# A change to a kernel

A Trainium2 kernel in Tile. Each change is traced through the code before it is run; then its result is given, and at the end why.

## The inputs

From the reference program:

~~~python
kernel_name = 'mk_hybrid_d2_jaxref_r8_9a4760'
~~~

The reference program's inputs, by name, type and shape:

~~~text
L0_attn_a_x: float32 [2, 512, 512]
L0_attn_a_Wq_d: float32 [512, 12]
L0_attn_a_bq_d: float32 [12]
L0_attn_a_W_qk: float32 [12, 128]
L0_attn_a_b_qk: float32 [128]
L0_attn_a_Wkv_d: float32 [512, 4]
L0_attn_a_bkv_d: float32 [4]
L0_attn_a_Wv_u: float32 [4, 512]
L0_attn_a_bv_u: float32 [512]
L0_attn_a_Wo: float32 [512, 512]
L0_attn_a_bo: float32 [512]
L0_attn_b_Wq: float32 [4096, 512]
L0_attn_b_Wkr: float32 [512, 512]
L0_attn_b_Wdk: float32 [512, 512]
L0_attn_b_Wupk: float32 [512, 512]
L0_attn_b_Wupv: float32 [1024, 512]
L0_attn_b_Wo: float32 [512, 4096]
L0_ffn_weight: float32 [512, 512]
L0_ffn_bias: float32 [512]
L0_ffn_lora_A: float32 [3, 16, 512]
L0_ffn_lora_B: float32 [3, 512, 16]
L0_ffn_lora_start_indices: int32 [4]
L1_attn_a_wq_a: float32 [192, 512]
L1_attn_a_q_norm_w: float32 [192]
L1_attn_a_wq_b: float32 [6144, 192]
L1_attn_a_wkv_a: float32 [128, 512]
L1_attn_a_kv_norm_w: float32 [64]
L1_attn_a_wkv_b: float32 [8192, 64]
L1_attn_a_wo: float32 [512, 4096]
L1_attn_b_qkv_w: float32 [512, 1536]
L1_attn_b_qkv_b: float32 [1536]
L1_attn_b_out_w: float32 [512, 512]
L1_attn_b_out_b: float32 [512]
L1_ffn_W_base: float32 [512, 512]
L1_ffn_b_base: float32 [512]
L1_ffn_W_router: float32 [8, 512]
L1_ffn_A: float32 [8, 16, 512]
L1_ffn_B: float32 [8, 512, 16]
~~~

## The kernel

This version passes the check below.

~~~python
from contextlib import ExitStack
import numpy as np
import concourse.bass as bass
import concourse.tile as tile
from concourse import mybir
from concourse._compat import with_exitstack
from concourse.masks import make_identity
F32 = mybir.dt.float32
I32 = mybir.dt.int32
AF = mybir.ActivationFunctionType
ALU = mybir.AluOpType
AX = mybir.AxisListType
B, S, D = 2, 512, 512
P = 128
NT = S // P
KC = D // P
NTILES = B * NT
H = 32
class Block:
    def __init__(self, ctx, tc, x, out):
        nc = self.nc = tc.nc
        self.tc = tc
        self.out = out
        pool = lambda name, bufs, **kw: ctx.enter_context(tc.tile_pool(name=name, bufs=bufs, **kw))
        self.const = pool("const", 1)
        self.w = pool("w", 2)
        self.work = pool("work", 2)
        self.small = pool("small", 6)
        self.psum = pool("psum", 2, space=bass.MemoryType.PSUM)
        self.x = []
        for t in range(NTILES):
            xt = self.const.tile([P, D], F32, tag=f"x{t}", name=f"x{t}")
            nc.sync.dma_start(out=xt, in_=x[t])
            self.x.append(xt)
        self.xT = [
            self.const.tile([P, KC, S], F32, tag=f"xT{b}", name=f"xT{b}") for b in range(B)
        ]
        self.ident = self.const.tile([P, P], F32, tag="ident", name="ident")
        make_identity(nc, self.ident)
        self.mhalf = self.const.tile([P, 1], F32, tag="mhalf", name="mhalf")
        nc.gpsimd.memset(self.mhalf, -0.5)
        self.masks = {}
        for name, value, width in (("where", -1e30, P), ("add", -66504.0, S)):
            m = self.const.tile([P, width], F32, tag=f"mask_{name}", name=f"mask_{name}")
            nc.gpsimd.memset(m, 0.0)
            nc.gpsimd.affine_select(
                out=m, in_=m, compare_op=ALU.is_ge, fill=value, base=0,
                pattern=[[-1, width]], channel_multiplier=1,
            )
            self.masks[name] = m
    def load(self, src, shape, tag, bufs=None, dtype=F32):
        t = self.w.tile(shape, dtype, tag=tag, name=tag, bufs=bufs)
        self.nc.sync.dma_start(out=t, in_=src)
        return t
    def load_row(self, src, width, tag, parts=P, dtype=F32):
        t = self.w.tile([parts, width], dtype, tag=tag, name=tag, bufs=1)
        self.nc.sync.dma_start(out=t, in_=src.broadcast_to([parts, width]))
        return t
    def bank(self, tag, bufs):
        return self.psum.tile([P, 512], F32, tag=tag, name=tag, bufs=bufs)
    def proj(self):
        return self.bank("pj", 2)
    def tr(self):
        return self.bank("tp", 2)
    def sc(self):
        return self.bank("sc", 3)
    def av(self):
        return self.bank("av", 1)
    def sm(self, width, tag):
        return self.small.tile([P, width], F32, tag=tag, name=tag)
    def chain(self, out, pairs):
        for i, (lhsT, rhs) in enumerate(pairs):
            self.nc.tensor.matmul(out, lhsT, rhs, start=(i == 0), stop=(i == len(pairs) - 1))
    def layernorm(self, t):
        nc = self.nc
        stats = self.sm(6, "ln_stats")
        nc.vector.bn_stats(stats, self.x[t])
        mv = self.sm(2, "ln_mv")
        nc.vector.bn_aggr(mv, stats)
        rstd = self.inv_sqrt(mv[:, 1:2], 1.0, 1e-5)
        xn = self.work.tile([P, D], F32, tag="xn", name="xn")
        nc.vector.tensor_scalar(xn, self.x[t], mv[:, 0:1], rstd, ALU.subtract, ALU.mult)
        tp = self.tr()
        for c in range(KC):
            nc.tensor.transpose(tp[:, bass.ts(c, P)], xn[:, bass.ts(c, P)], self.ident)
        nc.scalar.copy(
            self.xT[t // NT][:, :, bass.ts(t % NT, P)], tp.rearrange("p (c q) -> p c q", c=KC)
        )
    def inv_sqrt(self, v, scale, eps):
        ve = self.sm(1, "ve")
        self.nc.vector.tensor_scalar(ve, v, scale, eps, ALU.mult, ALU.add)
        r = self.sm(1, "rstd")
        self.nc.gpsimd.tensor_tensor(r, ve, self.mhalf, ALU.pow)
        return r
    def layernorm_all(self):
        for t in range(NTILES):
            self.layernorm(t)
    def add_bias(self, bias):
        for t in range(NTILES):
            self.nc.gpsimd.tensor_tensor(self.x[t], self.x[t], bias, ALU.add)
    def add_to_x(self, t, ps):
        self.nc.vector.tensor_tensor(self.x[t], ps, self.x[t], ALU.add)
    def softmax(self, qk, mask):
        nc = self.nc
        probs = self.work.tile([P, NT, S], F32, tag="probs", name="probs")
        for qt in range(NT):
            kv = (qt + 1) * P if mask == "where" else S
            ps = self.sc()
            lhsT, rhs = qk(qt, kv)
            nc.tensor.matmul(ps[:, :kv], lhsT, rhs, start=True, stop=True)
            if mask:
                part = ps[:, qt * P : kv]
                nc.vector.tensor_tensor(part, part, self.masks[mask][:, : kv - qt * P], ALU.add)
            nmax = self.sm(1, "nmax")
            nc.vector.tensor_reduce(nmax, ps[:, :kv], AX.X, ALU.max, negate=True)
            total = self.sm(1, "total")
            row = probs[:, qt, :kv]
            nc.scalar.activation(row, ps[:, :kv], AF.Exp, bias=nmax, scale=1.0, accum_out=total)
            inv = self.sm(1, "inv")
            nc.vector.reciprocal(inv, total)
            nc.gpsimd.tensor_scalar(row, row, inv, 1.0, ALU.mult, ALU.mult)
        return probs
    def attend(self, probs, values, out, causal, first=True, last=True):
        nc = self.nc
        pT = self.work.tile([P, NT, S], F32, tag="pT", name="pT")
        for kc in range(NT):
            q0 = kc if causal else 0
            tp = self.tr()
            for qt in range(q0, NT):
                nc.tensor.transpose(
                    tp[:, bass.ts(qt, P)], probs[:, qt, bass.ts(kc, P)], self.ident
                )
            copy = nc.scalar.copy if kc % 2 else nc.vector.tensor_copy
            copy(pT[:, kc, q0 * P :], tp[:, q0 * P :])
        for kc in range(NT):
            q0 = kc * P if causal else 0
            nc.tensor.matmul(
                out[:, q0:],
                values(kc),
                pT[:, kc, q0:],
                start=(first and kc == 0),
                stop=(last and kc == NT - 1),
            )
    @staticmethod
    def run_units(units):
        prev, hook = None, None
        for front, back, after in units:
            state = front()
            if hook:
                hook()
            hook = None
            if prev:
                prev[0](prev[1])
                hook = prev[2]
            prev = (back, state, after)
        if hook:
            hook()
        prev[0](prev[1])
        if prev[2]:
            prev[2]()
def attn_latent_small(k, a):
    nc, tc = k.nc, k.tc
    with ExitStack() as ctx:
        lp = ctx.enter_context(tc.tile_pool(name="a", bufs=2))
        one = lambda shape, tag: lp.tile(shape, F32, tag=tag, name=tag, bufs=1)
        wqd = k.load(a["a_wqd"], [P, KC, P], "w3", 6)
        wkvd = k.load(a["a_wkvd"], [P, KC, P], "w3", 6)
        wqk = k.load(a["a_wqk"], [P, 2, P], "a_wqk", 1)
        bqd = k.load(a["a_bqd"], [P, 1], "a_bqd", 1)
        bqk = k.load(a["a_bqk"], [P, 8], "a_bqk", 1)
        bkvc = k.load(a["a_bkvc"], [P, 1], "a_bkvc", 1)
        bkvr = k.load_row(a["a_bkvr"], 4, "a_bkvr")
        wvT = k.load(a["a_wvT"], [P, KC, 4], "a_wvT", 1)
        own = k.load(a["c_own"], [P, KC, H], "c_own", 1)
        bvu = k.load(a["a_bvu"], [P, KC], "a_bvu", 1)
        wo = k.load(a["a_wo"], [P, KC, D], "w8", 5)
        bo = k.load_row(a["a_bo"], D, "bias")
        spare = 4
        nm = []
        for i in range(3):
            m = one([P, NT, P], f"nm{i}")
            nc.gpsimd.memset(m, 0.0)
            nm.append(m)
        keys, qs, vals = [], [], []
        def prepare(b):
            for t in range(NT):
                k.layernorm(b * NT + t)
            xT = k.xT[b]
            ps = k.proj()
            k.chain(ps, [(wkvd[:, c], xT[:, c]) for c in range(KC)])
            ck = one([P, S], f"keys{b}")
            nc.vector.tensor_scalar(ck, ps, bkvc, None, ALU.add)
            keys.append(ck)
            ps = k.proj()
            k.chain(ps, [(wqd[:, c], xT[:, c]) for c in range(KC)])
            cq = one([P, S], "raw")
            nc.vector.tensor_scalar(cq, ps, bqd, None, ALU.add)
            q = one([P, 8, S], f"qs{b}")
            for t in range(8):
                g = t % 4
                rows = slice(32 * g, 32 * g + 32)
                ps = k.sc()
                nc.tensor.matmul(ps, wqk[rows, t // 4], cq[rows], start=True, stop=True)
                nc.vector.tensor_scalar(q[:, t], ps, bqk[:, t : t + 1], 0.5, ALU.add, ALU.mult)
            qs.append(q)
            vk = one([P, NT, 4, 32], f"vals{b}")
            nc.gpsimd.memset(vk, 0.0)
            for i in range(4):
                nc.gpsimd.memset(vk[:, :, i, 5 * i + 4 : 5 * i + 5], 1.0)
            ps = k.proj()
            for t in range(NT):
                k.chain(
                    ps[:, 4 * t : 4 * t + 4],
                    [(xT[:, c, bass.ts(t, P)], wkvd[:, c, 0:4]) for c in range(KC)],
                )
            for i in range(4):
                nc.vector.tensor_tensor(
                    vk[:, :, i, 5 * i : 5 * i + 4],
                    ps[:, : 4 * NT].rearrange("p (t d) -> p t d", d=4),
                    bkvr.unsqueeze(1).broadcast_to([P, NT, 4]),
                    ALU.add,
                )
            vals.append(vk)
        for b in range(B):
            prepare(b)
        wv_diag = one([P, KC, H, 4], "wv_diag")
        nc.vector.tensor_tensor(
            wv_diag,
            own.unsqueeze(3).broadcast_to([P, KC, H, 4]),
            wvT.unsqueeze(2).broadcast_to([P, KC, H, 4]),
            ALU.mult,
        )
        ps = k.proj()
        k.chain(ps, [(wv_diag[:, c].rearrange("p h d -> p (h d)"), wo[:, c]) for c in range(KC)])
        folded = one([P, D], "folded")
        nc.vector.tensor_copy(folded, ps)
        bv_rep = one([P, KC, P], "wv_diag")
        nc.vector.tensor_copy(bv_rep, bvu.unsqueeze(2).broadcast_to([P, KC, P]))
        ps = k.proj()
        k.chain(ps, [(bv_rep[:, c], wo[:, c]) for c in range(KC)])
        bias = one([P, D], "bias_all")
        nc.vector.tensor_tensor(bias, ps, bo, ALU.add)
        k.add_bias(bias)
        quartets = [(b, half, i) for b in range(B) for half in range(2) for i in range(4)]
        qm, probs, accs, ctxs = {}, {}, {}, {}
        rows = [slice(32 * g, 32 * g + 32) for g in range(4)]
        def scores(u, qt):
            b, half, i = quartets[u]
            q = qs[b][:, 4 * half + i]
            for g in range(4):
                ps = k.sc()
                nc.tensor.matmul(
                    ps, q[rows[g], bass.ts(qt, P)], keys[b][rows[g]], start=True, stop=True
                )
                at = 32 * g + spare
                nc.vector.tensor_reduce(
                    nm[u % 3][:, qt, at : at + 1], ps, AX.X, ALU.max, negate=True
                )
        def maxima(u):
            b, half, i = quartets[u]
            tp = k.tr()
            for qt in range(NT):
                nc.tensor.transpose(tp[:, bass.ts(qt, P)], nm[u % 3][:, qt], k.ident)
            t = lp.tile([P, S], F32, tag="qm", name="qm")
            nc.vector.tensor_tensor(t, tp, qs[b][:, 4 * half + i], ALU.add)
            qm[u] = t
        def transposed(u, kc):
            b, half, i = quartets[u]
            pt = k.work.tile([P, 4, S], F32, tag=("probs", "pT")[kc % 2], name="pt")
            probs[u, kc] = pt
            for g in range(4):
                ps = k.proj() if g % 2 else k.tr()
                nc.tensor.matmul(
                    ps, keys[b][rows[g], bass.ts(kc, P)], qm[u][rows[g]], start=True, stop=True
                )
                nc.scalar.activation(pt[:, g], ps, AF.Exp)
        def values(u, kc):
            b, half, i = quartets[u]
            if (i, kc) == (0, 0):
                accs[b, half] = k.av()
            acc = accs[b, half]
            pt = probs.pop((u, kc))
            for g in range(4):
                nc.tensor.matmul(
                    acc[rows[g]],
                    vals[b][:, kc, i],
                    pt[:, g],
                    start=((i, kc) == (0, 0)),
                    stop=((i, kc) == (3, NT - 1)),
                )
            if (i, kc) == (3, NT - 1):
                divide(b, half, acc)
        def divide(b, half, acc):
            raw = one([P, S], "raw")
            nc.scalar.copy(raw, acc)
            tp = k.tr()
            for qt in range(NT):
                nc.tensor.transpose(tp[:, bass.ts(qt, P)], raw[:, bass.ts(qt, P)], k.ident)
            part = tp.rearrange("p (n s) -> p n s", s=32)[:, :, 0:20].rearrange(
                "p n (i e) -> p n i e", e=5
            )
            inv = k.small.tile([P, 16, 4], F32, tag="inv_all", name="inv_all")
            nc.vector.reciprocal(inv, part[:, :, :, 4])
            if half == 0:
                ctxs[b] = one([P, 2, 16, 4, 4], "ctx")
            nc.vector.tensor_tensor(
                ctxs[b][:, half],
                part[:, :, :, 0:4],
                inv.unsqueeze(3).broadcast_to([P, 16, 4, 4]),
                ALU.mult,
            )
            if half == 1:
                project(b)
        def project(b):
            view = ctxs[b].rearrange("p e (t g) i d -> p t e (g i d)", g=4)
            flat = one([P, NT, P], "flat")
            nc.gpsimd.tensor_copy(flat.rearrange("p t (e f) -> p t e f", e=2), view)
            tp = k.tr()
            for t in range(NT):
                nc.tensor.transpose(tp[:, bass.ts(t, P)], flat[:, t], k.ident)
            ctxT = one([P, S], "ctxT")
            nc.scalar.copy(ctxT, tp)
            for t in range(NT):
                ps = k.proj()
                nc.tensor.matmul(ps, ctxT[:, bass.ts(t, P)], folded, start=True, stop=True)
                k.add_to_x(b * NT + t, ps)
        n = 4 * len(quartets)
        for s in range(n + 7):
            u, j = divmod(s - 5, 4)
            if j == 0 and 0 <= u < len(quartets):
                maxima(u)
            if s < n:
                scores(*divmod(s, 4))
            if 0 <= s - 6 < n:
                transposed(*divmod(s - 6, 4))
            if 0 <= s - 7 < n:
                values(*divmod(s - 7, 4))
def ffn_lora(k, a):
    nc, tc = k.nc, k.tc
    with ExitStack() as ctx:
        lp = ctx.enter_context(tc.tile_pool(name="f0", bufs=2))
        w = k.load(a["f0_w"], [P, KC, D], "w8", 5)
        la = k.load(a["f0_a"], [P, KC, 48], "w3", 6)
        lb = k.load(a["f0_b"], [48, D], "w3", 6)
        bias = k.load_row(a["f0_bias"], D, "bias")
        starts = k.load_row(a["f0_starts"], 4, "f0_starts", parts=48, dtype=I32)
        rows = k.load(a["c_lora"], [48, 3], "c_lora", 1)
        startf = lp.tile([48, 4], F32, tag="startf", name="startf")
        nc.vector.tensor_copy(startf, starts)
        coef = lp.tile([48, B], F32, tag="coef", name="coef")
        for b in range(B):
            c = lp.tile([48, 4], F32, tag="le", name="le")
            nc.vector.tensor_scalar(c, startf, float(b), None, ALU.is_le)
            r = lp.tile([48, 3], F32, tag="rank", name="rank")
            both = lp.tile([48, 2], F32, tag="both", name="both")
            nc.vector.tensor_tensor(both, c[:, 1:3], c[:, 2:4], ALU.mult)
            nc.vector.tensor_tensor(r[:, 0:2], c[:, 1:3], both, ALU.subtract)
            nc.vector.tensor_copy(r[:, 2:3], both[:, 1:2])
            nc.vector.tensor_tensor(r, r, rows, ALU.mult)
            nc.vector.tensor_reduce(coef[:, b : b + 1], r, AX.X, ALU.add)
        k.layernorm_all()
        k.add_bias(bias)
        for b in range(B):
            xT = k.xT[b]
            ps = k.proj()
            k.chain(ps[:48], [(la[:, c], xT[:, c]) for c in range(KC)])
            h = lp.tile([48, S], F32, tag="h", name="h")
            nc.vector.tensor_scalar(h, ps[:48], coef[:, b : b + 1], None, ALU.mult)
            for t in range(NT):
                cols = bass.ts(t, P)
                ps = k.sc()
                k.chain(ps, [(xT[:, c, cols], w[:, c]) for c in range(KC)] + [(h[:, cols], lb)])
                k.add_to_x(b * NT + t, ps)
def attn_gqa(k, a):
    nc, tc = k.nc, k.tc
    G, J = 8, 4
    with ExitStack() as ctx:
        lp = ctx.enter_context(tc.tile_pool(name="b", bufs=2))
        one = lambda shape, tag: lp.tile(shape, F32, tag=tag, name=tag, bufs=1)
        wdk = k.load(a["b_wdk"], [P, KC, D], "w8", 5)
        tables = {}
        for n in ("cosq", "sinq", "cosk", "sink"):
            tables[n] = one([P, S], n)
            nc.sync.dma_start(out=tables[n], in_=a["c_b_" + n])
        def load(g):
            return dict(
                wq=k.load(a["b_wq"][g], [P, KC, J * P], "w8", 5),
                wo=k.load(a["b_wo"][g], [P, J, D], "w8", 5),
                wkr=k.load(a["b_wkr"][g], [P, KC, P], "w3", 6),
                wupk=k.load(a["b_wupk"][g], [P, KC, P], "w3", 6),
                wupv=k.load(a["b_wupv"][g], [P, KC, P], "w3", 6),
            )
        w = load(0)
        k.layernorm_all()
        ckvT = []
        for b in range(B):
            ck = one([P, KC, S], f"ckvT{b}")
            for m in range(KC):
                ps = k.proj()
                k.chain(ps, [(wdk[:, c, bass.ts(m, P)], k.xT[b][:, c]) for c in range(KC)])
                nc.scalar.copy(ck[:, m], ps)
            ckvT.append(ck)
        def rope(ps, kind, out):
            cos, sin = tables["cos" + kind], tables["sin" + kind]
            t1 = lp.tile([P, S], F32, tag="t1", name="t1")
            t2 = lp.tile([P, S], F32, tag="t2", name="t2")
            nc.vector.tensor_tensor(t1, ps, cos, ALU.mult)
            nc.vector.tensor_tensor(t2[0:64], ps[64:128], sin[64:128], ALU.mult)
            nc.vector.tensor_tensor(t2[64:128], ps[0:64], sin[0:64], ALU.mult)
            nc.gpsimd.tensor_tensor(out, t1, t2, ALU.add)
        def prepare(w):
            kT, v = [], []
            for b in range(B):
                ps = k.proj()
                k.chain(
                    ps,
                    [(w["wkr"][:, c], k.xT[b][:, c]) for c in range(KC)]
                    + [(w["wupk"][:, c], ckvT[b][:, c]) for c in range(KC)],
                )
                kt = lp.tile([P, S], F32, tag=f"kT{b}", name=f"kT{b}")
                rope(ps, "k", kt)
                kT.append(kt)
                ps = k.proj()
                for t in range(NT):
                    k.chain(
                        ps[:, bass.ts(t, P)],
                        [(ckvT[b][:, c, bass.ts(t, P)], w["wupv"][:, c]) for c in range(KC)],
                    )
                vt = lp.tile([P, NT, P], F32, tag=f"v{b}", name=f"v{b}")
                nc.scalar.copy(vt.rearrange("p t d -> p (t d)"), ps)
                v.append(vt)
            return kT, v
        ctxs = {}
        def unit(w, kT, v, g, b, j):
            def front():
                ps = k.proj()
                k.chain(ps, [(w["wq"][:, c, bass.ts(j, P)], k.xT[b][:, c]) for c in range(KC)])
                q = lp.tile([P, S], F32, tag="q", name="q")
                rope(ps, "q", q)
                return k.softmax(lambda qt, kv: (q[:, bass.ts(qt, P)], kT[b][:, :kv]), "where")
            def back(probs):
                if j == 0:
                    ctxs[b] = lp.tile([P, J, S], F32, tag="ctxT", name="ctxT")
                av = k.av()
                k.attend(probs, lambda kc: v[b][:, kc], av, True)
                nc.scalar.copy(ctxs[b][:, j], av)
            def after():
                for t in range(NT):
                    ps = k.proj()
                    k.chain(ps, [(ctxs[b][:, i, bass.ts(t, P)], w["wo"][:, i]) for i in range(J)])
                    k.add_to_x(b * NT + t, ps)
            return front, back, after if j == J - 1 else None
        def units():
            nonlocal w
            for g in range(G):
                now = w
                if g + 1 < G:
                    w = load(g + 1)
                kT, v = prepare(now)
                for b in range(B):
                    for j in range(J):
                        yield unit(now, kT, v, g, b, j)
        k.run_units(units())
def attn_mla(k, a):
    nc, tc = k.nc, k.tc
    G, J = 8, 4
    QL, KL = 192, 64
    scale = float(1.0 / np.sqrt(np.float32(192)))
    with ExitStack() as ctx:
        lp = ctx.enter_context(tc.tile_pool(name="m", bufs=2))
        one = lambda shape, tag: lp.tile(shape, F32, tag=tag, name=tag, bufs=1)
        wa = k.load(a["m_wa"], [P, KC, QL + KL + 64], "w8", 5)
        nw = k.load_row(a["m_nw"], QL + KL, "m_nw")
        cosq, sinq = one([P, S], "cosq"), one([P, S], "sinq")
        nc.sync.dma_start(out=cosq[64:128], in_=a["c_m_cosq"])
        nc.sync.dma_start(out=sinq[64:128], in_=a["c_m_sinq"])
        cosk, sink = one([P, NT, 32], "cosk"), one([P, NT, 32], "sink")
        nc.sync.dma_start(out=cosk, in_=a["c_m_cosk"])
        nc.sync.dma_start(out=sink, in_=a["c_m_sink"])
        def load(g):
            w = dict(
                qn=k.load(a["m_wqn"][g], [P, J, QL], "w3", 6),
                wk=k.load(a["m_wk"][g], [P, J, KL], "w3", 6),
                wv=k.load(a["m_wv"][g], [P, J, KL], "w3", 6),
                wo=k.load(a["m_wo"][g], [P, J, D], "w8", 5),
                q0=lp.tile([P, J, P], F32, tag="q0", name="q0"),
                q1=lp.tile([64, J, P], F32, tag="q1", name="q1"),
            )
            nc.sync.dma_start(out=w["q0"][:, :, 64:128], in_=a["m_wpe0"][g])
            nc.sync.dma_start(out=w["q1"][:, :, 64:128], in_=a["m_wpe1"][g])
            return w
        w = load(0)
        k.layernorm_all()
        lat0 = [one([P, S], f"lat0_{b}") for b in range(B)]
        lat1 = [one([64, S], f"lat1_{b}") for b in range(B)]
        kT = [one([P, S], f"kT{b}") for b in range(B)]
        vals = [one([P, NT, KL], f"vals{b}") for b in range(B)]
        for t in range(NTILES):
            b, tt = divmod(t, NT)
            cols = bass.ts(tt, P)
            ps = k.proj()
            k.chain(ps[:, :320], [(k.xT[b][:, c, cols], wa[:, c]) for c in range(KC)])
            y = lp.tile([P, 320], F32, tag="y", name="y")
            for lo, hi in ((0, QL), (QL, QL + KL)):
                junk = lp.tile([P, QL], F32, tag="junk", name="junk")
                ss = k.sm(1, "ss")
                nc.scalar.activation(junk[:, : hi - lo], ps[:, lo:hi], AF.Square, accum_out=ss)
                r = k.inv_sqrt(ss, 1.0 / (hi - lo), 1e-6)
                nc.vector.scalar_tensor_tensor(
                    y[:, lo:hi], ps[:, lo:hi], r, nw[:, lo:hi], ALU.mult, ALU.mult
                )
            nc.vector.tensor_copy(vals[b][:, tt], y[:, QL : QL + KL])
            x1, x2 = ps[:, 256:288], ps[:, 288:320]
            co, si = cosk[:, tt], sink[:, tt]
            t1 = lp.tile([P, 4, 32], F32, tag="kr", name="kr")
            nc.vector.tensor_tensor(t1[:, 0], x1, co, ALU.mult)
            nc.vector.tensor_tensor(t1[:, 1], x2, si, ALU.mult)
            nc.vector.tensor_tensor(t1[:, 2], x1, si, ALU.mult)
            nc.vector.tensor_tensor(t1[:, 3], x2, co, ALU.mult)
            nc.vector.tensor_tensor(y[:, 256:288], t1[:, 0], t1[:, 1], ALU.subtract)
            nc.vector.tensor_tensor(y[:, 288:320], t1[:, 2], t1[:, 3], ALU.add)
            tp = k.tr()
            nc.tensor.transpose(tp[:, 0:P], y[:, 0:128], k.ident)
            nc.tensor.transpose(tp[:64, P : 2 * P], y[:, 128:192], k.ident)
            nc.tensor.transpose(tp[:, 2 * P : 3 * P], y[:, 192:320], k.ident)
            nc.scalar.copy(lat0[b][:, cols], tp[:, 0:P])
            nc.scalar.copy(lat1[b][:, cols], tp[:64, P : 2 * P])
            nc.scalar.copy(kT[b][:, cols], tp[:, 2 * P : 3 * P])
        def prepare(w):
            ps = k.proj()
            for j in range(J):
                nc.tensor.matmul(
                    ps[:, bass.ts(j, KL)], w["qn"][:, j, 0:P], w["wk"][:, j], start=True, stop=True
                )
            nc.vector.tensor_copy(
                w["q0"][:, :, 0:KL], ps[:, : J * KL].rearrange("p (j c) -> p j c", j=J)
            )
            ps = k.proj()
            for j in range(J):
                nc.tensor.matmul(
                    ps[:64, bass.ts(j, KL)], w["qn"][:, j, P:QL], w["wk"][:, j], start=True, stop=True
                )
            nc.vector.tensor_copy(
                w["q1"][:, :, 0:KL], ps[:64, : J * KL].rearrange("p (j c) -> p j c", j=J)
            )
            m = lp.tile([P, J // 2, D], F32, tag="fold", name="fold")
            for pair in range(J // 2):
                ps = k.proj()
                for e in range(2):
                    j = 2 * pair + e
                    nc.tensor.matmul(
                        ps[64 * e : 64 * e + 64], w["wv"][:, j], w["wo"][:, j], start=True, stop=True
                    )
                nc.scalar.copy(m[:, pair], ps)
            return m
        accs, ctxs = {}, {}
        def unit(w, m, b, j):
            pair, e = divmod(j, 2)
            def front():
                ps = k.proj()
                k.chain(ps, [(w["q0"][:, j], lat0[b]), (w["q1"][:, j], lat1[b])])
                q = lp.tile([P, S], F32, tag="q", name="q")
                t1 = lp.tile([P, S], F32, tag="t1", name="t1")
                t2 = lp.tile([P, S], F32, tag="t2", name="t2")
                nc.scalar.mul(q[0:64], ps[0:64], scale)
                pe = slice(64, 128)
                nc.vector.tensor_tensor(t1[pe], ps[pe], cosq[pe], ALU.mult)
                nc.vector.tensor_tensor(t2[64:96], ps[96:128], sinq[96:128], ALU.mult)
                nc.vector.tensor_tensor(t2[96:128], ps[64:96], sinq[64:96], ALU.mult)
                nc.gpsimd.tensor_tensor(q[pe], t1[pe], t2[pe], ALU.add)
                return k.softmax(lambda qt, kv: (q[:, bass.ts(qt, P)], kT[b][:, :kv]), "where")
            def back(probs):
                if j == 0:
                    ctxs[b] = lp.tile([P, J // 2, S], F32, tag="ctxT", name="ctxT")
                if e == 0:
                    accs[b] = k.av()
                k.attend(
                    probs, lambda kc: vals[b][:, kc], accs[b][64 * e : 64 * e + 64], True
                )
                if e == 1:
                    nc.scalar.copy(ctxs[b][:, pair], accs[b])
            def after():
                for t in range(NT):
                    ps = k.proj()
                    k.chain(ps, [(ctxs[b][:, i, bass.ts(t, P)], m[:, i]) for i in range(J // 2)])
                    k.add_to_x(b * NT + t, ps)
            return front, back, after if j == J - 1 else None
        def units():
            nonlocal w
            for g in range(G):
                now = w
                if g + 1 < G:
                    w = load(g + 1)
                m = prepare(now)
                for b in range(B):
                    for j in range(J):
                        yield unit(now, m, b, j)
        k.run_units(units())
def ffn_moe(k, a, last=False):
    nc, tc = k.nc, k.tc
    E, R = 8, 16
    with ExitStack() as ctx:
        lp = ctx.enter_context(tc.tile_pool(name="f1", bufs=3))
        w = k.load(a["f1_w"], [P, KC, D], "w8", 5)
        war = k.load(a["f1_ar"], [P, KC, E * R + E], "w3", 6)
        wb = k.load(a["f1_b"], [P, D], "w3", 6)
        bias = k.load_row(a["f1_bias"], D, "bias")
        order = k.load_row(a["c_order"], E, "c_order")
        k.layernorm_all()
        k.add_bias(bias)
        def best(p, name):
            top = k.sm(1, name)
            nc.vector.tensor_reduce(top, p, AX.X, ALU.max)
            cand = lp.tile([P, E], F32, tag="cand", name="cand")
            nc.vector.scalar_tensor_tensor(cand, p, top, order, ALU.is_equal, ALU.mult)
            first = k.sm(1, "first")
            nc.vector.tensor_reduce(first, cand, AX.X, ALU.max)
            hot = lp.tile([P, E], F32, tag="hot" + name, name="hot" + name)
            nc.vector.tensor_scalar(hot, cand, first, None, ALU.is_equal)
            return top, hot
        def front(t):
            b, cols = t // NT, bass.ts(t % NT, P)
            ps = k.proj()
            k.chain(ps[:, : E * R + E], [(k.xT[b][:, c, cols], war[:, c]) for c in range(KC)])
            logits = ps[:, E * R : E * R + E]
            nmax = k.sm(1, "nmax")
            nc.vector.tensor_reduce(nmax, logits, AX.X, ALU.max, negate=True)
            p = lp.tile([P, E], F32, tag="p", name="p")
            nc.scalar.activation(p, logits, AF.Exp, bias=nmax, scale=1.0)
            p1, hot1 = best(p, "p1")
            rest = lp.tile([P, E], F32, tag="rest", name="rest")
            nc.vector.scalar_tensor_tensor(rest, hot1, -2.0, p, ALU.mult, ALU.add)
            p2, hot2 = best(rest, "p2")
            both = k.sm(1, "both")
            nc.vector.tensor_tensor(both, p1, p2, ALU.add)
            inv = k.sm(1, "inv")
            nc.vector.reciprocal(inv, both)
            c1 = lp.tile([P, E], F32, tag="c1", name="c1")
            nc.vector.tensor_scalar(c1, hot1, p1, None, ALU.mult)
            c2 = lp.tile([P, E], F32, tag="c2", name="c2")
            nc.vector.scalar_tensor_tensor(c2, hot2, p2, c1, ALU.mult, ALU.add)
            comb = lp.tile([P, E], F32, tag="comb", name="comb")
            nc.vector.tensor_scalar(comb, c2, inv, 2.0, ALU.mult, ALU.mult)
            hw = lp.tile([P, E, R], F32, tag="hw", name="hw")
            nc.vector.tensor_tensor(
                hw,
                ps[:, : E * R].rearrange("p (e r) -> p e r", e=E),
                comb.unsqueeze(2).broadcast_to([P, E, R]),
                ALU.mult,
            )
            return hw
        def back(t, hw):
            b, cols = t // NT, bass.ts(t % NT, P)
            tp = k.tr()
            nc.tensor.transpose(tp[:, :P], hw.rearrange("p e r -> p (e r)"), k.ident)
            hT = lp.tile([P, P], F32, tag="hT", name="hT")
            nc.scalar.copy(hT, tp[:, :P])
            ps = k.sc()
            k.chain(ps, [(k.xT[b][:, c, cols], w[:, c]) for c in range(KC)] + [(hT, wb)])
            k.add_to_x(t, ps)
            if last:
                nc.sync.dma_start(out=k.out[t], in_=k.x[t])
        prev = None
        for t in range(NTILES):
            hw = front(t)
            if prev is not None:
                back(*prev)
            prev = (t, hw)
        back(*prev)
def attn_mha(k, a):
    nc, tc = k.nc, k.tc
    T = 4
    scale = 0.25
    with ExitStack() as ctx:
        lp = ctx.enter_context(tc.tile_pool(name="h", bufs=2))
        one = lambda shape, tag: lp.tile(shape, F32, tag=tag, name=tag, bufs=1)
        wq = k.load(a["h_wq"], [P, KC, D], "w8", 5)
        wk = k.load(a["h_wk"], [P, KC, D], "w8", 5)
        wv = k.load(a["h_wv"], [P, KC, D], "w8", 5)
        wo = k.load(a["h_wo"], [P, T, D], "w8", 5)
        bq = k.load(a["h_bq"], [P, T], "h_bq", 1)
        bk = k.load(a["h_bk"], [P, T], "h_bk", 1)
        bv = k.load_row(a["h_bv"], D, "h_bv")
        bo = k.load_row(a["h_bo"], D, "bias")
        turn = k.load(a["c_turn"], [P, P], "w3", 6)
        parity = k.load(a["c_parity"], [P, 2], "c_parity", 1)
        tables = {}
        for n in ("cos", "sin"):
            tables[n] = one([P, S], n)
            nc.sync.dma_start(out=tables[n], in_=a["c_h_" + n])
        k.layernorm_all()
        k.add_bias(bo)
        def rotated(b, w, bias, tt, out):
            ps = k.proj()
            k.chain(ps, [(w[:, c, bass.ts(tt, P)], k.xT[b][:, c]) for c in range(KC)])
            y = lp.tile([P, S], F32, tag="y", name="y")
            nc.scalar.activation(y, ps, AF.Identity, bias=bias[:, tt : tt + 1], scale=1.0)
            ps = k.proj()
            nc.tensor.matmul(ps, turn, y, start=True, stop=True)
            t2 = lp.tile([P, S], F32, tag="t2", name="t2")
            nc.vector.tensor_tensor(t2, ps, tables["sin"], ALU.mult)
            nc.gpsimd.tensor_tensor(out, y, tables["cos"], ALU.mult)
            nc.gpsimd.tensor_tensor(out, out, t2, ALU.add)
        def values(b):
            v = lp.tile([P, NT, H, 32], F32, tag="v", name="v")
            nc.gpsimd.memset(v, 0.0)
            for t in range(NT):
                ps = k.proj()
                k.chain(ps, [(k.xT[b][:, c, bass.ts(t, P)], wv[:, c]) for c in range(KC)])
                for e in range(2):
                    pick = lambda z: z.rearrange("p (n e d) -> p n e d", e=2, d=16)[:, :, e]
                    nc.vector.tensor_tensor(
                        v[:, t].rearrange("p (n e) s -> p n e s", e=2)[:, :, e, 16 * e : 16 * e + 16],
                        pick(ps),
                        pick(bv),
                        ALU.add,
                    )
            return v
        def heads(b, tt):
            q = lp.tile([P, S], F32, tag="q", name="q")
            rotated(b, wq, bq, tt, q)
            kr = lp.tile([P, S], F32, tag="kr", name="kr")
            rotated(b, wk, bk, tt, kr)
            kk = lp.tile([P, 2, S], F32, tag="kk", name="kk")
            for e in range(2):
                nc.gpsimd.tensor_scalar(
                    kk[:, e], kr, parity[:, e : e + 1], scale, ALU.mult, ALU.mult
                )
            return q, kk
        accs, ctxs = {}, {}
        def unit(b, tt, n, q, kk, v):
            g, e = divmod(n, 2)
            rows = slice(32 * g, 32 * g + 32)
            def front():
                return k.softmax(
                    lambda qt, kv: (q[rows, bass.ts(qt, P)], kk[rows, e, :kv]), "add"
                )
            def back(probs):
                if tt == 0 and n == 0:
                    ctxs[b] = one([P, T, S], "ctxT")
                if n == 0:
                    accs[b] = k.av()
                k.attend(
                    probs,
                    lambda kc: v[:, kc, 8 * tt + n],
                    accs[b][rows],
                    False,
                    first=(e == 0),
                    last=(e == 1),
                )
                if n == 7:
                    nc.scalar.copy(ctxs[b][:, tt], accs[b])
            def after():
                for t in range(NT):
                    ps = k.proj()
                    k.chain(ps, [(ctxs[b][:, i, bass.ts(t, P)], wo[:, i]) for i in range(T)])
                    k.add_to_x(b * NT + t, ps)
            return front, back, after if (tt, n) == (T - 1, 7) else None
        def units():
            for b in range(B):
                v = values(b)
                for tt in range(T):
                    q, kk = heads(b, tt)
                    for n in range(8):
                        yield unit(b, tt, n, q, kk, v)
        k.run_units(units())
@with_exitstack
def kernel_body(ctx: ExitStack, tc: tile.TileContext, a: dict, out: bass.AP):
    k = Block(ctx, tc, a["x"], out)
    attn_latent_small(k, a)
    ffn_lora(k, a)
    attn_gqa(k, a)
    ffn_lora(k, a)
    attn_mla(k, a)
    ffn_moe(k, a)
    attn_mha(k, a)
    ffn_moe(k, a, last=True)
def _kmajor(w):
    return w.reshape(-1, P, w.shape[-1]).transpose(1, 0, 2)
def _constants():
    p = np.arange(P)
    f = np.float32
    c = {}
    c["c_own"] = (
        np.arange(H)[None, None, :] == (np.arange(KC)[None, :, None] * 8 + p[:, None, None] // 16)
    ).astype(f)
    c["c_lora"] = (np.arange(48)[:, None] // 16 == np.arange(3)).astype(f)
    c["c_order"] = (8.0 - np.arange(8, dtype=f))[None, :]
    c["c_parity"] = ((p[:, None] // 16) % 2 == np.arange(2)).astype(f)
    turn = np.zeros((P, P), f)
    for m in range(P):
        if m % 16 < 8:
            turn[m + 8, m] = -1.0
        else:
            turn[m - 8, m] = 1.0
    c["c_turn"] = turn
    pos = np.arange(S, dtype=f)
    inv = (1.0 / 10000.0 ** (np.arange(0, 128, 2, dtype=f) / f(128))).astype(f)
    ang = np.outer(pos, inv).astype(f)
    cos = np.concatenate([np.cos(ang), np.cos(ang)], -1).T
    sin = np.concatenate([np.sin(ang), -np.sin(ang)], -1).T
    scale = f(1.0) / np.sqrt(f(128))
    rot = (np.arange(64) < 32)[:, None]
    rot = np.concatenate([rot, rot])
    c["c_b_cosq"], c["c_b_sinq"] = cos * scale, sin * scale
    c["c_b_cosk"], c["c_b_sink"] = np.where(rot, cos, f(1)), np.where(rot, sin, f(0))
    inv = (1.0 / 10000.0 ** (np.arange(0, 64, 2, dtype=f) / f(64))).astype(f)
    ang = np.outer(pos, inv).astype(f)
    cos, sin = np.cos(ang), np.sin(ang)
    scale = f(1.0) / np.sqrt(f(192))
    c["c_m_cosq"] = np.concatenate([cos, cos], -1).T * scale
    c["c_m_sinq"] = np.concatenate([sin, -sin], -1).T * scale
    c["c_m_cosk"] = cos.reshape(NT, P, 32).transpose(1, 0, 2)
    c["c_m_sink"] = sin.reshape(NT, P, 32).transpose(1, 0, 2)
    inv = (1.0 / 10000.0 ** (np.arange(0, 8, dtype=f) / f(8))).astype(f)
    ang = np.outer(pos, inv).astype(f)
    cos, sin = np.tile(np.cos(ang), (1, 16)).T, np.tile(np.sin(ang), (1, 16)).T
    c["c_h_cos"], c["c_h_sin"] = cos, sin
    return {n: np.ascontiguousarray(v, dtype=f) for n, v in c.items()}
def _layout(i):
    o = {}
    o["x"] = i["L0_attn_a_x"].reshape(NTILES, P, D)
    wide = lambda w, n: np.pad(w, ((0, 0), (0, 32 - n)))
    wide = lambda w, n: np.pad(w, ((0, 0), (0, 32 - n)))
    wide = lambda w, n: np.pad(w, ((0, 0), (0, 32 - n)))
    o["a_wqd"] = _kmajor(np.tile(wide(i["L0_attn_a_Wq_d"], 12), 4))
    o["a_bqd"] = np.tile(np.pad(i["L0_attn_a_bq_d"], (0, 20)), 4).reshape(P, 1)
    o["a_wkvd"] = _kmajor(np.tile(wide(i["L0_attn_a_Wkv_d"], 4), 4))
    spare = np.zeros(28, np.float32)
    spare[0] = 1.0
    o["a_bkvc"] = np.tile(np.concatenate([i["L0_attn_a_bkv_d"], spare]), 4).reshape(P, 1)
    o["a_bkvr"] = i["L0_attn_a_bkv_d"].reshape(1, 4)
    wqk = i["L0_attn_a_W_qk"].reshape(12, 2, 4, 4, 4).transpose(0, 1, 3, 2, 4)
    wqk = np.pad(wqk, ((0, 20), (0, 0), (0, 0), (0, 0), (0, 28))).reshape(32, 2, 4, P)
    o["a_wqk"] = wqk.transpose(2, 0, 1, 3).reshape(P, 2, P)
    bqk = i["L0_attn_a_b_qk"].reshape(2, 4, 4, 4).transpose(0, 2, 1, 3)
    o["a_bqk"] = np.pad(bqk, ((0, 0), (0, 0), (0, 0), (0, 28))).reshape(8, P).T
    o["a_wvT"] = _kmajor(i["L0_attn_a_Wv_u"].T)
    o["a_bvu"] = i["L0_attn_a_bv_u"].reshape(KC, P).T
    o["a_wo"] = _kmajor(i["L0_attn_a_Wo"])
    o["a_bo"] = i["L0_attn_a_bo"].reshape(1, D)
    o["f0_w"] = _kmajor(i["L0_ffn_weight"].T)
    o["f0_bias"] = i["L0_ffn_bias"].reshape(1, D)
    o["f0_a"] = _kmajor(i["L0_ffn_lora_A"].reshape(48, D).T)
    o["f0_b"] = i["L0_ffn_lora_B"].transpose(0, 2, 1).reshape(48, D)
    o["f0_starts"] = i["L0_ffn_lora_start_indices"].reshape(1, 4)
    heads = lambda w, n: w.reshape(n, w.shape[0] // n, w.shape[1])
    groups = lambda w: w.transpose(0, 2, 1).reshape(8, KC, P, -1).transpose(0, 2, 1, 3)
    o["b_wdk"] = _kmajor(i["L0_attn_b_Wdk"].T)
    o["b_wq"] = groups(heads(i["L0_attn_b_Wq"], 8))
    for name, at, src in (("b_wkr", 0, "L0_attn_b_Wkr"), ("b_wupk", 32, "L0_attn_b_Wupk")):
        w = heads(i[src], 8)
        pad = np.zeros((8, P, D), w.dtype)
        pad[:, at : at + 32] = w[:, :32]
        pad[:, at + 64 : at + 96] = w[:, 32:]
        o[name] = groups(pad)
    o["b_wupv"] = groups(heads(i["L0_attn_b_Wupv"], 8))
    o["b_wo"] = i["L0_attn_b_Wo"].T.reshape(8, 4, P, D).transpose(0, 2, 1, 3)
    deal = lambda w, ax: np.concatenate(
        [w.take(range(0, 64, 2), ax), w.take(range(1, 64, 2), ax)], ax
    )
    wkva = i["L1_attn_a_wkv_a"]
    o["m_wa"] = _kmajor(
        np.concatenate([i["L1_attn_a_wq_a"], wkva[:64], deal(wkva[64:], 0)]).T
    )
    o["m_nw"] = np.concatenate([i["L1_attn_a_q_norm_w"], i["L1_attn_a_kv_norm_w"]]).reshape(1, 256)
    wqb = i["L1_attn_a_wq_b"].reshape(8, 4, 192, 192)
    o["m_wqn"] = wqb[:, :, :128].transpose(0, 2, 1, 3)
    wpe = deal(wqb[:, :, 128:], 2).transpose(0, 3, 1, 2)
    o["m_wpe0"], o["m_wpe1"] = wpe[:, :128], wpe[:, 128:]
    wkvb = i["L1_attn_a_wkv_b"].reshape(8, 4, 256, 64)
    o["m_wk"] = wkvb[:, :, :128].transpose(0, 2, 1, 3)
    o["m_wv"] = wkvb[:, :, 128:].transpose(0, 2, 1, 3)
    o["m_wo"] = i["L1_attn_a_wo"].T.reshape(8, 4, P, D).transpose(0, 2, 1, 3)
    o["f1_w"] = _kmajor(i["L1_ffn_W_base"].T)
    o["f1_ar"] = _kmajor(np.concatenate([i["L1_ffn_A"].reshape(P, D), i["L1_ffn_W_router"]]).T)
    o["f1_b"] = i["L1_ffn_B"].transpose(0, 2, 1).reshape(P, D)
    o["f1_bias"] = i["L1_ffn_b_base"].reshape(1, D)
    wqkv, bqkv = i["L1_attn_b_qkv_w"], i["L1_attn_b_qkv_b"]
    for n, name in enumerate("qkv"):
        o["h_w" + name] = _kmajor(wqkv[:, n * D : (n + 1) * D])
    o["h_bq"] = bqkv[:D].reshape(KC, P).T
    o["h_bk"] = bqkv[D : 2 * D].reshape(KC, P).T
    o["h_bv"] = bqkv[2 * D :].reshape(1, D)
    o["h_wo"] = _kmajor(i["L1_attn_b_out_w"])
    o["h_bo"] = i["L1_attn_b_out_b"].reshape(1, D)
    return o
def kernel(**inputs):
    import concourse.bacc as bacc
    from concourse.bass_utils import run_bass_kernel_spmd
    inputs = {n: np.asarray(v) for n, v in inputs.items()}
    arrays = {n: np.ascontiguousarray(v) for n, v in _layout(inputs).items()}
    arrays |= _constants()
    nc = bacc.Bacc("TRN2", target_bir_lowering=False, num_devices=1)
    aps = {
        n: nc.dram_tensor(f"in_{n}", v.shape, mybir.dt.from_np(v.dtype), kind="ExternalInput").ap()
        for n, v in arrays.items()
    }
    out = nc.dram_tensor("out_0", (NTILES, P, D), F32, kind="ExternalOutput").ap()
    with tile.TileContext(nc) as tc:
        kernel_body(tc, aps, out)
    r = run_bass_kernel_spmd(nc, [{f"in_{n}": v for n, v in arrays.items()}], core_ids=[0])
    return r.results[0]["out_0"].reshape(B, S, D)
~~~

## The check

Each version is built for the chip and then run in the instruction-level simulator with its race detector on. The run must end, and the outputs must be finite and agree with the reference within bounds. A version can fail by a data race, a semaphore race, a deadlock, NaN or inf, wrong values, a read of memory that it has not written, or a refusal by the build. The simulator fills memory that was never written with NaN and refuses most reads of bytes that still belong to an earlier tile. Tile gives a tile its slot at its first write; tiles of one tag take their slots in the order in which the code first writes them, while other ready work may be reordered; a deadlock over slots is found when the kernel is built.

## Change 1, to the kernel above

~~~diff
--- before.py
+++ after.py
@@ -27,6 +27,7 @@
         self.work = pool("work", 2)
         self.small = pool("small", 6)
         self.psum = pool("psum", 2, space=bass.MemoryType.PSUM)
+        self.turns = 0
         self.x = []
         for t in range(NTILES):
             xt = self.const.tile([P, D], F32, tag=f"x{t}", name=f"x{t}")
@@ -66,6 +67,12 @@
         return self.bank("sc", 3)
     def av(self):
         return self.bank("av", 1)
+    def turn(self):
+        self.turns = (self.turns + 1) % 8
+        tag, bufs = (
+            ("sc", 3), ("pj", 2), ("tp", 2), ("sc", 3), ("pj", 2), ("tp", 2), ("sc", 3), ("av", 1)
+        )[self.turns]
+        return self.bank(tag, bufs)
     def sm(self, width, tag):
         return self.small.tile([P, width], F32, tag=tag, name=tag)
     def chain(self, out, pairs):
@@ -142,6 +149,34 @@
                 stop=(last and kc == NT - 1),
             )
     @staticmethod
+    def run_quartets(n, score, maxima, transposed, values, after):
+        due = []
+        for u in range(-1, n + 1):
+            pieces = [due.pop(0)] if due else []
+            for j in range(NT):
+                for m, (kind, g) in enumerate(
+                    ((0, 0), (1, 1), (0, 2), (1, 3), (0, 1), (1, 0), (0, 3), (1, 2))
+                    if j
+                    else ((0, 0), (0, 1), (0, 2), (0, 3), (1, 0), (1, 1), (1, 2), (1, 3))
+                ):
+                    if kind == 0 and u + 1 < n:
+                        score(u + 1, j, g)
+                    if kind == 1 and 0 <= u < n:
+                        transposed(u, j, g)
+                if pieces and j < 3:
+                    of, done = pieces[0]
+                    if done < len(after):
+                        after[done](of)
+                        pieces[0] = (of, done + 1)
+            for of, done in pieces:
+                for f in after[done:]:
+                    f(of)
+            if 0 <= u < n:
+                values(u)
+                due.append((u, 0))
+            if u + 1 < n:
+                maxima(u + 1)
+    @staticmethod
     def run_units(units):
         prev, hook = None, None
         for front, back, after in units:
@@ -177,7 +212,7 @@
         bo = k.load_row(a["a_bo"], D, "bias")
         spare = 4
         nm = []
-        for i in range(3):
+        for i in range(2):
             m = one([P, NT, P], f"nm{i}")
             nc.gpsimd.memset(m, 0.0)
             nm.append(m)
@@ -242,58 +277,65 @@
         nc.vector.tensor_tensor(bias, ps, bo, ALU.add)
         k.add_bias(bias)
         quartets = [(b, half, i) for b in range(B) for half in range(2) for i in range(4)]
-        qm, probs, accs, ctxs = {}, {}, {}, {}
+        qm, probs, sums, ctxs = {}, {}, {}, {}
         rows = [slice(32 * g, 32 * g + 32) for g in range(4)]
-        def scores(u, qt):
+        def score(u, qt, g):
             b, half, i = quartets[u]
-            q = qs[b][:, 4 * half + i]
-            for g in range(4):
-                ps = k.sc()
-                nc.tensor.matmul(
-                    ps, q[rows[g], bass.ts(qt, P)], keys[b][rows[g]], start=True, stop=True
-                )
-                at = 32 * g + spare
-                nc.vector.tensor_reduce(
-                    nm[u % 3][:, qt, at : at + 1], ps, AX.X, ALU.max, negate=True
-                )
+            ps = k.turn()
+            nc.tensor.matmul(
+                ps,
+                qs[b][rows[g], 4 * half + i, bass.ts(qt, P)],
+                keys[b][rows[g]],
+                start=True,
+                stop=True,
+            )
+            at = 32 * g + spare
+            nc.vector.tensor_reduce(
+                nm[u % 2][:, qt, at : at + 1], ps, AX.X, ALU.max, negate=True
+            )
         def maxima(u):
             b, half, i = quartets[u]
-            tp = k.tr()
+            tp = k.turn()
             for qt in range(NT):
-                nc.tensor.transpose(tp[:, bass.ts(qt, P)], nm[u % 3][:, qt], k.ident)
+                nc.tensor.transpose(tp[:, bass.ts(qt, P)], nm[u % 2][:, qt], k.ident)
             t = lp.tile([P, S], F32, tag="qm", name="qm")
             nc.vector.tensor_tensor(t, tp, qs[b][:, 4 * half + i], ALU.add)
             qm[u] = t
-        def transposed(u, kc):
+        def transposed(u, kc, g):
             b, half, i = quartets[u]
-            pt = k.work.tile([P, 4, S], F32, tag=("probs", "pT")[kc % 2], name="pt")
-            probs[u, kc] = pt
-            for g in range(4):
-                ps = k.proj() if g % 2 else k.tr()
-                nc.tensor.matmul(
-                    ps, keys[b][rows[g], bass.ts(kc, P)], qm[u][rows[g]], start=True, stop=True
-                )
-                nc.scalar.activation(pt[:, g], ps, AF.Exp)
-        def values(u, kc):
+            if g == 0 or (u, kc) not in probs:
+                tag, bufs = (("probs", 2), ("pT", 2), ("w8", 5))[(4 * u + kc) % 3]
+                pool = k.w if tag == "w8" else k.work
+                probs[u, kc] = pool.tile([P, 4, S], F32, tag=tag, name="pt", bufs=bufs)
+            ps = k.turn()
+            nc.tensor.matmul(
+                ps, keys[b][rows[g], bass.ts(kc, P)], qm[u][rows[g]], start=True, stop=True
+            )
+            nc.scalar.activation(probs[u, kc][:, g], ps, AF.Exp)
+        def values(u):
             b, half, i = quartets[u]
-            if (i, kc) == (0, 0):
-                accs[b, half] = k.av()
-            acc = accs[b, half]
-            pt = probs.pop((u, kc))
-            for g in range(4):
-                nc.tensor.matmul(
-                    acc[rows[g]],
-                    vals[b][:, kc, i],
-                    pt[:, g],
-                    start=((i, kc) == (0, 0)),
-                    stop=((i, kc) == (3, NT - 1)),
-                )
-            if (i, kc) == (3, NT - 1):
-                divide(b, half, acc)
-        def divide(b, half, acc):
-            raw = one([P, S], "raw")
-            nc.scalar.copy(raw, acc)
-            tp = k.tr()
+            acc = k.turn()
+            for kc in range(NT):
+                pt = probs.pop((u, kc))
+                for g in range(4):
+                    nc.tensor.matmul(
+                        acc[rows[g]],
+                        vals[b][:, kc, i],
+                        pt[:, g],
+                        start=(kc == 0),
+                        stop=(kc == NT - 1),
+                    )
+            if i == 0:
+                sums[b, half] = one([P, S], "raw")
+                nc.scalar.copy(sums[b, half], acc)
+            else:
+                nc.vector.tensor_tensor(sums[b, half], acc, sums[b, half], ALU.add)
+        def divide(u):
+            b, half, i = quartets[u]
+            if i < 3:
+                return
+            raw = sums[b, half]
+            tp = k.turn()
             for qt in range(NT):
                 nc.tensor.transpose(tp[:, bass.ts(qt, P)], raw[:, bass.ts(qt, P)], k.ident)
             part = tp.rearrange("p (n s) -> p n s", s=32)[:, :, 0:20].rearrange(
@@ -309,32 +351,32 @@
                 inv.unsqueeze(3).broadcast_to([P, 16, 4, 4]),
                 ALU.mult,
             )
-            if half == 1:
-                project(b)
-        def project(b):
+        def flatten(u):
+            b, half, i = quartets[u]
+            if (half, i) != (1, 3):
+                return
             view = ctxs[b].rearrange("p e (t g) i d -> p t e (g i d)", g=4)
             flat = one([P, NT, P], "flat")
             nc.gpsimd.tensor_copy(flat.rearrange("p t (e f) -> p t e f", e=2), view)
-            tp = k.tr()
+            ctxs[b] = flat
+        def project(u):
+            b, half, i = quartets[u]
+            if (half, i) != (1, 3):
+                return
+            flat = ctxs[b]
+            tp = k.turn()
             for t in range(NT):
                 nc.tensor.transpose(tp[:, bass.ts(t, P)], flat[:, t], k.ident)
             ctxT = one([P, S], "ctxT")
             nc.scalar.copy(ctxT, tp)
             for t in range(NT):
-                ps = k.proj()
+                ps = k.turn()
                 nc.tensor.matmul(ps, ctxT[:, bass.ts(t, P)], folded, start=True, stop=True)
                 k.add_to_x(b * NT + t, ps)
-        n = 4 * len(quartets)
-        for s in range(n + 7):
-            u, j = divmod(s - 5, 4)
-            if j == 0 and 0 <= u < len(quartets):
-                maxima(u)
-            if s < n:
-                scores(*divmod(s, 4))
-            if 0 <= s - 6 < n:
-                transposed(*divmod(s - 6, 4))
-            if 0 <= s - 7 < n:
-                values(*divmod(s - 7, 4))
+        with tc.manual_schedule(engines={mybir.EngineType.PE}):
+            k.run_quartets(
+                len(quartets), score, maxima, transposed, values, [divide, flatten, project]
+            )
 def ffn_lora(k, a):
     nc, tc = k.nc, k.tc
     with ExitStack() as ctx:
~~~

### Trace

1. Hunks in order.
 - `Block.__init__` adds the counter `self.turns`.
 - `turn()` picks a PSUM tag from an eight-entry cycle over sc(3), pj(2), tp(2), av(1).
 - `run_quartets` is a new driver: it interleaves `score(u + 1, j, g)` with `transposed(u, j, g)`, runs pieces of `after`, then `values(u)`, then `maxima(u + 1)`.
 - The `nm` tiles go from three to two.
 - `score` handles one g per call and indexes `nm[u % 2]`.
 - `maxima` uses `turn()` and `nm[u % 2]`.
 - `transposed` handles one g per call and takes tiles from tags probs, pT or w8.
 - `values` handles all four kc of a quartet, with its own accumulator bank and an SBUF sum under tag "raw".
 - `divide`, `flatten` and `project` take u and are split.
 - The old step loop gives way to `manual_schedule` on PE with `run_quartets`.

2. PSUM banks. The tuple in `turn()` names sc three times, pj twice, tp twice and av once, with bufs 3, 2, 2, 1. That is eight banks, the same tags and counts as `proj`, `tr`, `sc` and `av`. Each tile is [P, 512] F32, which is 2 KiB, one bank. The first call raises turns to 1 and takes pj; the eighth returns to index 0, sc. The space sum is unchanged.

3. Does any PSUM tile outlive its turn and block PE, whose order is now fixed? A score tile is read by one `tensor_reduce`, a transposed tile by one Exp, an accumulator by one copy or add. Each reader follows its matmul in the code and needs no later PE instruction. The `acc` of `values(u)` is filled by 16 matmuls with no `turn()` between them. No cycle arises through PSUM.

4. `nm` with two buffers. At trip u = -1, scores of quartet 0 fill nm[0] and `maxima(0)` reads it. At trip u = 0, scores of quartet 1 fill nm[1] and `maxima(1)` reads it. At trip u = 1, quartet 2 rewrites nm[0], whose transposes stand earlier in the code, so the tracked WAR dependency orders them. Columns other than 4, 36, 68 and 100 stay zero from the memset. This closes, as does `qm` with two slots: `qm[u + 1]` is made after all of quartet u's uses.

5. The order in which `transposed` is called. For j = 0 the list is `((0, 0), (0, 1), (0, 2), (0, 3), (1, 0), (1, 1), (1, 2), (1, 3))`, so kind 1 sees g = 0, 1, 2, 3. For j = 1, 2, 3 the list is `((0, 0), (1, 1), (0, 2), (1, 3), (0, 1), (1, 0), (0, 3), (1, 2))`, so kind 1 sees g = 1, 3, 0, 2. The allocation test is `if g == 0 or (u, kc) not in probs:`. Does the test create one tile per (u, kc) in both orders?

6. Running it for u = 0.
 - kc = 0: g = 0 allocates tile A0 (tag probs, index 0 % 3 = 0); g = 1, 2, 3 find the key. One tile, all four quarters written.
 - kc = 1: g = 1 finds no key and allocates A1 (tag pT). Exp writes A1[:, 1], and g = 3 writes A1[:, 3]. Then g = 0 makes the first half of the `or` true, so a second `pool.tile` call makes B1 and `probs[u, kc]` is rebound to it. Exp writes B1[:, 0], and g = 2 writes B1[:, 2].
 - kc = 2 (w8) and kc = 3 (probs again) repeat the pattern.
 Every kc above 0 of every quartet therefore splits its four quarters over two tiles.

7. What reads them: `pt = probs.pop((u, kc))` yields the last binding, B1. The loop `for g in range(4)` passes `pt[:, g]` as the moving operand. For kc = 1, g = 0 reads written bytes; g = 1 reads B1[:, 1], which no instruction writes, and g = 3 reads B1[:, 3], likewise unwritten. A1 is never read by anything. Nothing memsets the tile. The suspicion of step 5 is thus a real read of unwritten data, fixed by the Python order and independent of the schedule.

8. What those bytes hold. Tag pT has two slots and `attend`, its other user, has not run yet. If A1 still holds slot 0 when B1 is first written, B1 takes slot 1, never written in this kernel, and the read meets the NaN fill. If A1 was already released and B1 lands on the same slot, the bytes hold A1's exponentials, which belong to an earlier tile, and that read is refused. For kc = 3 the probs tag has A0 live in one slot, so the two kc = 3 tiles must share the other, and the unwritten quarters are the earlier tile's bytes there for certain. No slot choice makes it legal.

9. Could a slot deadlock come first, at build? Tag probs in u = 0 needs A0, then A3, then B3. A3's only accessors are two Exps, which stand before B3's first write, so A3 is released and B3 gets its slot. Tag pT needs A1 and B1 with two slots. Tag w8 has five slots with `wo` in one and two more used. `values(0)` frees all before quartet 1's tiles; for u = 1 the tags start at 4 % 3 = 1, pT, with the same counts. No deadlock is seen. The builder's handling of `manual_schedule` is not printed, so it is not judged.

10. "raw" and the sums. `raw` has bufs=1. `cq` releases it after `prepare`. `values` at i = 0 takes it, i = 1, 2, 3 add into it on VectorE with one PSUM and one SBUF input, which the Trainium skill's PSUM page permits. `divide` for i = 3 runs at j = 0 of the next trip, before that trip's `values` with i = 0 makes the next sum. This order is sound.

11. `divide`, `flatten`, `project` go at j = 0, 1, 2. `due` gets (u, 0) after `values(u)`, and the next trip pops it; trip u = n runs the last three with no score or transposed call. `flatten` stores `flat` in `ctxs[b]` and `project` reads it. GpSimd copies SBUF to SBUF, so the rule against PSUM operands is kept.

12. Accumulation flags. Each `values` takes a fresh bank with `start=(kc == 0)` on each 32-partition quadrant. The PSUM page says the cleared region is bank times written quadrants, so the four g groups do not clear one another. This part would hold.

13. Weighing. The certain fault is the second tile from `g == 0 or`: the matmul of kc = 1, g = 1 in `values(0)` is the first instruction to take bytes its tile never wrote. The visible form may be NaN (E) where the slot is virgin, or a refusal where an earlier tile owned it; both are that same unwritten read, so G ranks first and E second. Nothing found earlier in the build stands in its way. The forecast is that this version fails.

Verdict before the run: it reads memory that it has not written, or goes out of bounds (chance of passing: 3 in 100).

### Result

The version read memory that it had not written, or went out of bounds.

~~~text
RuntimeError: Attempt to read data for sbuf tensor pt_520 (id: 89) accessed memory that's uninitialized
~~~

## Trying a fix

Steps 6 and 7 found this fault: the message names an SBUF tensor `pt_520`, a tile of `transposed`, read while uninitialized. A repair must bind one tile per `(u, kc)` in either call order; dropping `g == 0 or` does so and keeps the interleaving.

~~~diff
--- before.py
+++ after.py
@@ -304,5 +304,5 @@
         def transposed(u, kc, g):
             b, half, i = quartets[u]
-            if g == 0 or (u, kc) not in probs:
+            if (u, kc) not in probs:
                 tag, bufs = (("probs", 2), ("pT", 2), ("w8", 5))[(4 * u + kc) % 3]
                 pool = k.w if tag == "w8" else k.work
~~~

The first call for each `(u, kc)` now makes the only tile, and all four quarters are written before `values(u)` pops it. Each quartet holds at most two tiles of probs or pT, within their two slots, and `wo` leaves room in w8. The remaining risk is a fault that the early stop hid, such as a race or deviation in the new sums; none is visible in the code. Chance of passing: 91 in 100.

The patched version passed the check.

The run confirms that one tile per `(u, kc)` removes the unwritten read, and no other fault showed in the simulator; the patched version was not run on a chip. The patch cures the fault: all four quarters now go into the tile that `values` pops. It gives up nothing of the change and adds no order.

## Why change 1 failed

Most reads are legal only on bytes written to that same tile, and each `pool.tile` call makes a new tile, however alike the tag and name. The first half comes from the statement of the check, the second from the code, where the dictionary is rebound. Before the change, one call of `transposed` made the tile and filled all four quarters in its own loop, so no calling order could split them.

What a chip would compute (not run) hangs on the slots. Where the second tile lies in another slot than the first, the matmuls would take whatever bytes lay in those quarters, while the exponentials for g = 1 and 3 sit in a tile nobody reads. Where it takes over the first tile's slot with nothing written there in between, those quarters would still hold these exponentials, right only by luck of the allocation.

The trace in hindsight. Steps 5 to 7 decided it: the calling order against the `or`, then the popped second tile. Of the two outcomes that steps 8 and 13 left open, NaN or a refusal, the run was stopped by a refusal of uninitialized memory. Step 9 left the handling of `manual_schedule` open; the failing run reached a read in the simulator, so the build had accepted it and found no slot deadlock, and the patched version passed with it as well. The sums and accumulation flags that steps 10 and 12 judged sound also went through in that passing run.

To carry over. When a change reorders the calls that fill one shared tile, check that the allocation test fires once per tile in every order used, not on an index that used to come first.
